# A change to a kernel

A Trainium2 kernel in raw Bass. Each change is traced through the code before it is run; then its result is given, and at the end why.

## The inputs

The reference program's inputs, by name, type and shape:

~~~text
x: float32 [128, 128, 256]
adj: int32 [128, 128, 128]
L0_gnn_W_fc: float32 [32, 256]
L0_gnn_W_attn: float32 [1, 64]
L1_gnn_attn_w: float32 [3, 512]
L1_gnn_attn_b: float32 [3]
L1_gnn_W1: float32 [3, 256, 1024]
L1_gnn_b1: float32 [3, 1024]
L1_gnn_W2: float32 [3, 1024, 256]
L1_gnn_b2: float32 [3, 256]
L1_gnn_g1: float32 [3, 256]
L1_gnn_beta1: float32 [3, 256]
L1_gnn_g2: float32 [3, 256]
L1_gnn_beta2: float32 [3, 256]
~~~

## The kernel

This version passes the check below. Parts that the changes do not touch are left out, as marked.

~~~python
from contextlib import ExitStack
import concourse.bass as bass
from concourse import mybir
ALU = mybir.AluOpType
ACT = mybir.ActivationFunctionType
AX = mybir.AxisListType.X
F32 = mybir.dt.float32
F32R = mybir.dt.float32r
BF16 = mybir.dt.bfloat16
I32 = mybir.dt.int32
P = 128
T = 4
# ... lines 13 to 18 left out
    def nth(self, unit, per=1, j=None):
        return unit * per + (per if j is None else j) + self.off * per
    def nth0(self, group, per=1, j=None):
        return group * per + (per if j is None else j) + self.off0 * per
def build(nc, x, adj, w_fc, w_attn0, attn_w, attn_b, w1, b1, w2, b2, g1, beta1, g2, beta2, out):
    B, N, D = x.shape
    L = w1.shape[0]
    F = w1.shape[2]
    O = w_fc.shape[0]
    K1 = D // P
    C = F // P
# ... lines 30 to 35 stand in the diff
        return n % PER // CH
    def group(n):
        return n // PER * CH + n % CH
    x_u = x.rearrange("(g t) n d -> g n t d", t=T)
    adj_u = adj.rearrange("(g t) n m -> g n t m", t=T)
    out_u = out.rearrange("(g t) n d -> g n t d", t=T)
    xs_u = nc.dram_tensor("x_scratch", (L * G, P, T, D), F32, kind="Internal").ap()
    r_u = nc.dram_tensor("r_scratch", (G, P, T, D), F32, kind="Internal").ap()
    m_u = nc.dram_tensor("m_scratch", (G, P, T, P // 2), I32, kind="Internal").ap()
    ctx = ExitStack()
    with ctx:
        def sb(name, shape, dt=F32):
            return ctx.enter_context(nc.sbuf_tensor(name, shape, dt))
        def sem(name):
            return ctx.enter_context(nc.semaphore(name))
# ... lines 51 to 57 left out
        g2_row = sb("g2_row", [P, L, D])
        beta2_row = sb("beta2_row", [P, L, D])
        aw_row = sb("aw_row", [P, L, 2 * D])
        ab_col = sb("ab_col", [P, L])
# ... lines 62 to 65 left out
        v_row = sb("v_row", [P, 2, D])
        ident = sb("ident", [P, P])
        ident_b = sb("ident_b", [P, P], BF16)
# ... lines 69 to 71 left out
        xb = [sb(f"xb{i}", [P, T, D]) for i in range(2)]
# ... lines 73 to 75 left out
        g_hi = sb("g_hi", [P, C, T * P], F32R)
        g_lo = sb("g_lo", [P, C, T * P], F32R)
        e1 = sb("e1", [P, T, P])
        e2 = sb("e2", [P, T, P])
        et = sb("et", [P, T, P])
        wfc = et[0:O, :, :].rearrange("p t m -> p (t m)")[:, 0:D]
        ub = sb("ub", [P, T, D])
# ... lines 83 to 92 stand in the diff
        rinv = sb("rinv", [P, T])
        st1 = sb("st1", [P, T, 6])
        mv1 = sb("mv1", [P, T, 2])
        ve1 = sb("ve1", [P, T])
        rs1 = sb("rs1", [P, T])
        st2 = sb("st2", [P, T, 6])
        mv2 = sb("mv2", [P, T, 2])
        ve2 = sb("ve2", [P, T])
        rs2 = sb("rs2", [P, T])
        xin = [sb(f"xin{i}", [P, T, D]) for i in range(2)]
        h0 = [sb(f"h0_{i}", [P, T, D]) for i in range(2)]
        elu_e = vb
        elu_r = sb("elu_r", [P, T, D])
        et0 = sb("et0", [P, T, P])
        m0 = sb("m0", [P, T, P], BF16)
        dots0 = sb("dots0", [P, 2, T])
        small0 = sb("small0", [P, 5, T])
        cc0 = sb("cc0", [P, 2, T])
# ... lines 111 to 113 left out
        mv3 = sb("mv3", [P, T, 2])
        ve3 = sb("ve3", [P, T])
        rs3 = sb("rs3", [P, T])
        nm3 = sb("nm3", [P, T])
        st4 = sb("st4", [P, T, 6])
        mv4 = sb("mv4", [P, T, 2])
        ve4 = sb("ve4", [P, T])
        rs4 = sb("rs4", [P, T])
        nm4 = sb("nm4", [P, T])
# ... lines 123 to 131 stand in the diff
        zeroed = sem("zeroed")
        ident_ready = sem("ident_ready")
# ... lines 134 to 139 left out
        adj_in = sem("adj_in")
        x_in = sem("x_in")
        y_out = sem("y_out")
        r_in = sem("r_in")
        m_in = sem("m_in")
# ... lines 145 to 150 stand in the diff
        dots_ready = sem("dots_ready")
        scores_ready = sem("scores_ready")
        max_steps = sem("max_steps")
        cc_ready = sem("cc_ready")
        e12_ready = sem("e12_ready")
        e_ready = sem("e_ready")
        rinv_ready = sem("rinv_ready")
        et_ps = sem("et_ps")
        et_ready = sem("et_ready")
        agg_done = sem("agg_done")
        u_done = sem("u_done")
        st1_ready = sem("st1_ready")
        mv1_ready = sem("mv1_ready")
        ve1_ready = sem("ve1_ready")
        rs1_ready = sem("rs1_ready")
        z_ready = sem("z_ready")
        h_scaled = sem("h_scaled")
        h_ready = sem("h_ready")
        zt_ps = sem("zt_ps")
        zt_hi_ready = sem("zt_hi_ready")
        zt_lo_ready = sem("zt_lo_ready")
        ff1_done = sem("ff1_done")
# ... lines 173 to 178 stand in the diff
        mv2_ready = sem("mv2_ready")
        ve2_ready = sem("ve2_ready")
        rs2_ready = sem("rs2_ready")
        z2_ready = sem("z2_ready")
        xo_scaled = sem("xo_scaled")
        xo_shifted = sem("xo_shifted")
        xo_ready = sem("xo_ready")
        masks0_ready = sem("masks0_ready")
        dots0_ready = sem("dots0_ready")
        scores0_ready = sem("scores0_ready")
        max0_steps = sem("max0_steps")
        cc0_ready = sem("cc0_ready")
        e12_0_ready = sem("e12_0_ready")
        e0_ready = sem("e0_ready")
        rinv0_ready = sem("rinv0_ready")
        et0_ps = sem("et0_ps")
        et0_ready = sem("et0_ready")
        agg0_done = sem("agg0_done")
        elu_parts = sem("elu_parts")
        elu_sum = sem("elu_sum")
        x1_ready = sem("x1_ready")
        st3_ready = sem("st3_ready")
        mv3_ready = sem("mv3_ready")
        ve3_ready = sem("ve3_ready")
        rs3_ready = sem("rs3_ready")
        nm3_ready = sem("nm3_ready")
        x_made = sem("x_made")
        st4_ready = sem("st4_ready")
        mv4_ready = sem("mv4_ready")
        ve4_ready = sem("ve4_ready")
        rs4_ready = sem("rs4_ready")
        nm4_ready = sem("nm4_ready")
        h0_ready = sem("h0_ready")
# ... lines 212 to 221 stand in the diff
        def middle(s):
# ... lines 223 to 245 stand in the diff
        def _(sp):
            def spread(v):
# ... lines 248 to 272 left out
                    sp.dma_start(raw2[l % 2][k][:, :, :], w2[l].rearrange("(c p) d -> p c d", p=P)[
                        :, k * HC:(k + 1) * HC, :]).then_inc(w_in[l], 16)
# ... lines 275 to 285 stand in the diff
                    sp.dma_start(m1[(s + 3) % 2][:, :, :].bitcast(I32), pick(m_u, st, group(s + 3))).then_inc(m_in, 16)
                    if layer(s + 3) == 0 and (group(s + 3) < CH or group(s + 3) == G - 1):
                        sp.wait_ge(h_out, 16 * st.nth0(group(s + 3)))
                    if live(s + 1):
# ... lines 290 to 323 stand in the diff
            sp.wait_ge(h_out, 16 * G)
            sp.wait_ge(m_out, 16 * G)
        @block.tensor
        def _(pe):
# ... lines 328 to 332 left out
            for l in range(L):
                pe.wait_ge(w_in[l], 16 * 2 * K1)
                for c in range(C):
                    for k in range(K1):
                        mm = pe.matmul(ps_u[0][:, l * C + c:l * C + c + 1],
                                       raw1[l % 2][k].rearrange("p t d -> p (t d)")[:, c * P:(c + 1) * P],
                                       beta1_col[:, l, k:k + 1], start=(k == 0), stop=(k == K1 - 1))
                mm.then_inc(b1_ps, 1)
            pe.wait_ge(b1_ready, 1)
# ... lines 342 to 356 stand in the diff
                    pe.matmul(ps_u[t // 2][:, t % 2 * D:(t % 2 + 1) * D], weights[:, t, :], rows[:, t, :],
# ... lines 358 to 363 stand in the diff
                        return
# ... lines 365 to 398 stand in the diff
                    if late(s - 1) is not None:
                        pe.wait_ge(elu_parts, st.nth0(late(s - 1)))
                    if live(s):
                        pe.wait_ge(zt_lo_ready, st.nth(s))
                    aggregate(et, xb[(s + 1) % 2], agg_done)
                hidden(1)
# ... lines 405 to 417 stand in the diff
                    pe.wait_ge(z_ready, st.nth(s + 1))
                    for k in range(K1):
                        for t in range(T):
# ... lines 421 to 448 stand in the diff
            for l in range(L):
                act.wait_ge(const_in, 16 * 12)
                act.wait_ge(w_in[l], 16 * 2 * K1)
                for k in range(K1):
                    act.activation(w1_hi[:, l, k, :], raw1[l % 2][k].rearrange("p t d -> p (t d)"), ACT.Copy,
                                   scale=g1_col[:, l, k:k + 1]).then_inc(w_hi_ready, 1)
                    act.activation(w2_hi[:, l, k * HC:(k + 1) * HC, :], raw2[l % 2][k][:, :, :],
# ... lines 456 to 464 stand in the diff
            def norm_relu(dst, src, rs, nm):
                for t in range(T):
                    a = act.activation(dst[:, t, :], src[:, t, :], ACT.Relu, bias=nm[:, t:t + 1], scale=rs[:, t:t + 1])
# ... lines 468 to 486 stand in the diff
                        a = act.activation(zt_hi[:, k, :], ps_u[k][:, :], ACT.Copy)
# ... lines 488 to 501 stand in the diff
                        src = ps_u[t // 2][:, t % 2 * D:(t % 2 + 1) * D]
                        act.activation(elu_e[:, t, :], src, ACT.Exp, scale=rinv0[:, t:t + 1])
                        a = act.activation(elu_r[:, t, :], src, ACT.Relu, scale=rinv0[:, t:t + 1])
                    a.then_inc(elu_parts, 1)
                if live(s + 2):
                    act.wait_ge(et_ps, st.nth(s + 2))
# ... lines 508 to 526 stand in the diff
            done = [0]
            def link(ins):
                done[0] += 1
                ins.then_inc(pro, 1)
                dve.wait_ge(pro, done[0])
# ... lines 532 to 536 left out
            for l in range(L):
                dve.wait_ge(w_in[l], 16 * 2 * K1)
                for k in range(K1):
                    dve.wait_ge(w_hi_ready, 2 * (K1 * l + k) + 1)
                    dve.scalar_tensor_tensor(out=w1_lo[:, l, k, :], in0=raw1[l % 2][k].rearrange("p t d -> p (t d)"),
                                             scalar=g1_col[:, l, k:k + 1], in1=w1_hi[:, l, k, :].bitcast(F32),
                                             op0=ALU.mult, op1=ALU.subtract).then_inc(w_ready, 1)
                    dve.wait_ge(w_hi_ready, 2 * (K1 * l + k) + 2)
                    dve.tensor_tensor(w2_lo[:, l, k * HC:(k + 1) * HC, :], raw2[l % 2][k][:, :, :],
                                      w2_hi[:, l, k * HC:(k + 1) * HC, :].bitcast(F32),
                                      ALU.subtract).then_inc(w_ready, 1)
# ... lines 548 to 555 stand in the diff
                    dve.tensor_scalar(sm[:, 1, :], dot[:, 0, :], per_head, None, ALU.add).then_inc(steps_sem, 1)
                dve.wait_ge(steps_sem, nth(u, 3, 1))
                dve.tensor_tensor(sm[:, 2, :], sm[:, 0, :], sm[:, 1, :], ALU.add).then_inc(steps_sem, 1)
                dve.wait_ge(steps_sem, nth(u, 3, 2))
                dve.scalar_tensor_tensor(out=sm[:, 3, :], in0=sm[:, 2, :], scalar=SLOPE, in1=sm[:, 2, :],
                                         op0=ALU.mult, op1=ALU.max).then_inc(steps_sem, 1)
                dve.wait_ge(steps_sem, nth(u, 3, 3))
                dve.tensor_tensor(cols[:, 0, :], sm[:, 1, :], sm[:, 3, :], ALU.subtract)
                dve.scalar_tensor_tensor(out=cols[:, 1, :], in0=sm[:, 1, :], scalar=SLOPE, in1=sm[:, 3, :],
                                         op0=ALU.mult, op1=ALU.subtract).then_inc(ready, 1)
# ... lines 566 to 573 left out
            def row_dots(nth, u, dot, rows, vec, ready):
                for t in range(T):
                    for j in range(2):
                        if t:
                            dve.wait_ge(ready, nth(u, 2 * T, 2 * t + j - 1))
                        dve.tensor_tensor_reduce(junk[:, j, :], rows[:, t, :], vec(j), 1.0, 0.0,
                                                 ALU.mult, ALU.add, dot[:, j, t:t + 1]).then_inc(ready, 1)
            def statistics(rows, st_t, ready):
                for t in range(T):
                    ins = dve.bn_stats(st_t[:, t, :], rows[:, t, :])
                ins.then_inc(ready, 1)
            def variance(nth, u, st_t, mv, ve, mv_ready, ve_ready):
                for t in range(T):
                    ins = dve.bn_aggr(mv[:, t, :], st_t[:, t, :])
# ... lines 588 to 644 stand in the diff
                    dve.wait_ge(scores_ready, st.nth(s + 2))
# ... lines 646 to 670 stand in the diff
                                             in0=elu_e.rearrange("p t d -> p (t d)"), scalar=1.0,
# ... lines 672 to 718 stand in the diff
            pool.memset(ident[:, :], 0.0).then_inc(zeroed, 1)
            pool.memset(ident_b[:, :], 0.0).then_inc(zeroed, 1)
            pool.wait_ge(zeroed, 2)
            for m in (ident, ident_b):
# ... lines 723 to 728 left out
            def all_graphs(row):
                return row.unsqueeze(1).to_broadcast((P, T, D))
            def take_waits():
                pool.tensor_tensor(spare[:, :], neg_half[:, 0:1], neg_half[:, 0:1], ALU.mult)
            def inverse_root(value, ve, rs, ve_ready, rs_ready):
                pool.wait_ge(ve_ready, value)
                pool.tensor_tensor(rs[:, :], ve[:, :], neg_half[:, :], ALU.pow).then_inc(rs_ready, 1)
# ... lines 736 to 760 stand in the diff
                    if live(s - 1):
                        pool.wait_ge(v_done, st.nth(s - 1, 2))
                    h = hb[(s + 1) % 2]
# ... lines 764 to 771 stand in the diff
                    if v0:
                        pool.wait_ge(scores0_ready, st.nth0(v0 - 1))
                    take_waits()
                    pool.tensor_scalar(m0[:, :, :], adj_i[:, :, :], 0.0, -BIG,
                                       ALU.is_equal, ALU.mult).then_inc(masks0_ready, 1)
                    pool.wait_ge(masks0_ready, st.nth0(v0))
                    pool.tensor_tensor(adj_i[:, :, :], adj_i[:, :, :], eye_i[:, :].unsqueeze(1).to_broadcast((P, T, P)),
                                       ALU.add).then_inc(masks_sum, 1)
                    pool.wait_ge(masks_sum, st.nth0(v0))
                    if v0:
                        pool.wait_ge(m_out, 16 * st.nth0(v0 - 1))
# ... lines 783 to 788 stand in the diff
def kernel(**inputs):
# ... lines 790 to 803 left out
~~~

## The check

Each version is built for the chip and then run in the instruction-level simulator with its race detector on. The run must end, and the outputs must be finite and agree with the reference within bounds. A version can fail by a data race, a semaphore race, a deadlock, NaN or inf, wrong values, a read of memory that it has not written, or a refusal by the build. The simulator fills memory that was never written with NaN and refuses most reads of bytes that still belong to an earlier tile.

## Change 1, to the kernel above

~~~diff
--- before.py
+++ after.py
@@ -30,6 +30,7 @@
     G = B // T
     CH = 8
     PER = L * CH
+    FILL = 7
     U = L * G
     assert N == P and K1 == 2 and C == 8 and L == 3 and G % CH == 0
     def layer(n):
@@ -83,10 +84,11 @@
         vb = sb("vb", [P, T, D])
         xo = sb("xo", [P, T, D])
         adj_i = sb("adj_i", [P, T, P], I32)
+        g_full = adj_i.rearrange("p t m -> p (t m)").bitcast(F32)
         m1 = [sb(f"m1_{i}", [P, T, P], BF16) for i in range(2)]
         m_new = sb("m_new", [P, T, P], BF16)
         dots = [sb(f"dots_{i}", [P, 2, T]) for i in range(2)]
-        junk = e2.rearrange("p t m -> p (t m)").rearrange("p (j d) -> p j d", j=2)
+        junk = ub
         small = sb("small", [P, 5, T])
         cc = sb("cc", [P, 2, T])
         rsum = sb("rsum", [P, T])
@@ -123,9 +125,11 @@
         HC = C // 2
         raw1 = [xb, [ub, vb]]
         raw2 = [hb, [xo, elu_r]]
-        bank = [ctx.enter_context(nc.psum_tensor(f"bank{i}", [P, 512], F32)) for i in range(5)]
-        ps_y = bank[3:5]
+        bank = [ctx.enter_context(nc.psum_tensor(f"bank{i}", [P, 512], F32)) for i in range(4)]
+        ps_y = bank[2:4]
+        turn = [0, 1, 2, 3, 0, 2, 1, 3]
         ps_s = ctx.enter_context(nc.psum_tensor("ps_s", [P, T * P], F32))
+        ps_s0 = ctx.enter_context(nc.psum_tensor("ps_s0", [P, T * P], F32))
         ps_u = [ctx.enter_context(nc.psum_tensor(f"ps_u{i}", [P, 512], F32)) for i in range(2)]
         const_in = sem("const_in")
         w_in = [sem(f"w_in{l}") for l in range(L)]
@@ -145,6 +149,7 @@
         m_out = sem("m_out")
         h_out = sem("h_out")
         xin_in = sem("xin_in")
+        xr_in = sem("xr_in")
         r_out = sem("r_out")
         masks_sum = sem("masks_sum")
         masks_ready = sem("masks_ready")
@@ -173,6 +178,7 @@
         g_hi_ready = sem("g_hi_ready")
         gelu_done = sem("gelu_done")
         g_lo_ready = sem("g_lo_ready")
+        g_lo_pool = sem("g_lo_pool")
         ff2_done = sem("ff2_done")
         v_done = sem("v_done")
         st2_ready = sem("st2_ready")
@@ -212,10 +218,10 @@
         def live(u):
             return 0 <= u < U
         def early_step(v):
-            return v - 6 if v < CH else 2 + L * (v - CH)
-        stage_of = {early_step(v) + j: {} for v in range(G) for j in range(3)}
+            return v - FILL if v < CH else 2 + L * (v - CH)
+        stage_of = {early_step(v) + j: {} for v in range(G) for j in range(4)}
         for v in range(G):
-            for j in range(3):
+            for j in range(4):
                 stage_of[early_step(v) + j][j] = v
         def early(s):
             return stage_of.get(s, {}).get(0)
@@ -223,23 +229,31 @@
             return stage_of.get(s, {}).get(1)
         def late(s):
             return stage_of.get(s, {}).get(2)
-        def slot(v):
-            return v % 2 if v < CH else 0
-        def before(v):
-            return next((w for w in range(v - 1, -1, -1) if slot(w) == slot(v)), None)
+        def end(s):
+            return stage_of.get(s, {}).get(3)
+        def residual_x(v):
+            return xin[1] if v < CH else xin[0]
+        def made(v):
+            return xin[1] if v < CH else h0[v % 2]
+        POOL_LOW = (2, 5)
+        def low_done(eng, st, s, c):
+            own = [b for b in range(c + 1) if b in POOL_LOW]
+            eng.wait_ge(g_lo_ready, st.nth(s, C - len(POOL_LOW), c + 1 - len(own)))
+            if own:
+                eng.wait_ge(g_lo_pool, st.nth(s, len(POOL_LOW), len(own)))
         def pick(units, st, u):
             if isinstance(st.off, int):
                 return units[u]
             return units[bass.ds(st.off0 + u, 1)].rearrange("o n t d -> (o n) t d")
         def steps(eng, body):
-            for s in range(-6, PER):
+            for s in range(-FILL, PER):
                 body(Step(s))
             n = G // CH - 2
             with eng.Fori(0, n) as i:
                 i = nc.s_assert_within(i, 0, n - 1, skip_runtime_bounds_check_because="the loop ends before n")
                 for s in range(PER, 2 * PER):
                     body(Step(s, i * PER, i * CH))
-            for s in range(U - PER, U + 1):
+            for s in range(U - PER, U + 2):
                 body(Step(s))
         block = ctx.enter_context(nc.Block())
         @block.sync
@@ -275,11 +289,13 @@
             sp.wait_ge(w_hi_ready, 2 * K1 * L)
             def body(st):
                 s = st.s
-                v = early(s)
-                if v is not None:
-                    if v:
-                        sp.wait_ge(masks_ready, st.nth0(v - 1))
-                    sp.dma_start(adj_i[:, :, :], pick(adj_u, st, v)).then_inc(adj_in, 16)
+                v0, v2, v3 = early(s), late(s), end(s)
+                if v0 is not None:
+                    if v0 > CH:
+                        sp.wait_ge(x1_ready, st.nth0(v0 - 1))
+                    elif v0:
+                        sp.wait_ge(h0_ready, st.nth0(v0 - 1))
+                    sp.dma_start(xin[0][:, :, :], pick(x_u, st, v0)).then_inc(xin_in, 16)
                 if live(s + 3):
                     if live(s + 2):
                         sp.wait_ge(scores_ready, st.nth(s + 2))
@@ -290,34 +306,36 @@
                         sp.wait_ge(u_done, st.nth(s + 1))
                     sp.dma_start(xb[(s + 3) % 2][:, :, :],
                                  pick(xs_u, st, layer(s + 3) * G + group(s + 3))).then_inc(x_in, 16)
-                if live(s - 1):
-                    sp.wait_ge(xo_ready, st.nth(s - 1))
-                    l, g = layer(s - 1), group(s - 1)
+                if live(s - 2):
+                    if s >= PER and live(s + 4) and layer(s + 4) == 0 and group(s + 4) % CH == CH - 1:
+                        sp.wait_ge(h_out, 16 * st.nth0(group(s + 4)))
+                    sp.wait_ge(xo_ready, st.nth(s - 2))
+                    l, g = layer(s - 2), group(s - 2)
                     dst = pick(out_u, st, g) if l == L - 1 else pick(xs_u, st, (l + 1) * G + g)
                     sp.dma_start(dst, xo[:, :, :]).then_inc(y_out, 16)
-                if live(s) and layer(s) == L - 1:
-                    sp.dma_start(xin[1][:, :, :], pick(r_u, st, group(s))).then_inc(r_in, 16)
-                v = late(s)
-                if v is not None:
-                    sp.wait_ge(x1_ready, st.nth0(v))
-                    sp.dma_start(pick(r_u, st, v), elu_r[:, :, :]).then_inc(r_out, 16)
-                v = early(s)
-                if v is not None:
-                    if v and v <= CH:
-                        sp.wait_ge(st4_ready, st.nth0(v - 1))
-                    if before(v) is not None:
-                        sp.wait_ge(x1_ready, st.nth0(before(v)))
-                    sp.dma_start(xin[slot(v)][:, :, :], pick(x_u, st, v)).then_inc(xin_in, 16)
-                v = early(s)
-                if v is not None:
-                    sp.wait_ge(masks_ready, st.nth0(v))
-                    sp.dma_start(pick(m_u, st, v), m_new[:, :, :].bitcast(I32)).then_inc(m_out, 16)
-                v = late(s)
-                if v is not None:
-                    sp.wait_ge(r_out, 16 * st.nth0(v))
-                    sp.wait_ge(m_out, 16 * st.nth0(v))
-                    sp.wait_ge(x_made, st.nth0(v))
-                    sp.dma_start(pick(xs_u, st, v), h0[slot(v)][:, :, :]).then_inc(h_out, 16)
+                if live(s - 1) and layer(s - 1) == L - 1:
+                    sp.dma_start(xin[1][:, :, :], pick(r_u, st, group(s - 1))).then_inc(r_in, 16)
+                if v0 is not None:
+                    if live(s):
+                        sp.wait_ge(g_lo_pool, st.nth(s, 2))
+                    if v0:
+                        sp.wait_ge(masks_ready, st.nth0(v0 - 1))
+                    sp.dma_start(adj_i[:, :, :], pick(adj_u, st, v0)).then_inc(adj_in, 16)
+                if v3 is not None:
+                    sp.wait_ge(r_out, 16 * st.nth0(v3))
+                    sp.wait_ge(m_out, 16 * st.nth0(v3))
+                    sp.wait_ge(x_made, st.nth0(v3))
+                    sp.dma_start(pick(xs_u, st, v3), made(v3)[:, :, :]).then_inc(h_out, 16)
+                if v2 is not None and v2 < CH:
+                    if v2:
+                        sp.wait_ge(h_out, 16 * st.nth0(v2 - 1))
+                    sp.dma_start(xin[1][:, :, :], pick(x_u, st, v2)).then_inc(xr_in, 16)
+                if v0 is not None:
+                    sp.wait_ge(masks_ready, st.nth0(v0))
+                    sp.dma_start(pick(m_u, st, v0), m_new[:, :, :].bitcast(I32)).then_inc(m_out, 16)
+                if v2 is not None:
+                    sp.wait_ge(x1_ready, st.nth0(v2))
+                    sp.dma_start(pick(r_u, st, v2), elu_r[:, :, :]).then_inc(r_out, 16)
             steps(sp, body)
             sp.wait_ge(y_out, 16 * U)
             sp.wait_ge(r_out, 16 * G)
@@ -342,15 +360,20 @@
             pe.wait_ge(w_ready, 2 * K1 * L)
             pe.wait_ge(w_hi_ready, 2 * K1 * L)
             pe.wait_ge(ident_ready, 2)
-            def score_rows(mask, dot, done):
-                for t in range(T):
-                    pe.matmul(ps_s[:, t * P:(t + 1) * P], dot[:, 1, t:t + 1].to_broadcast((P, P)), ident[:, :],
+            def score_rows(scores, mask, dot, done):
+                for t in range(T):
+                    pe.matmul(scores[:, t * P:(t + 1) * P], dot[:, 1, t:t + 1].to_broadcast((P, P)), ident[:, :],
                               is_transpose=True, start=(t == 0), stop=True, skip_group_check=True)
-                pe.matmul(ps_s[:, :], ident_b[:, :], mask.rearrange("p t m -> p (t m)"),
+                pe.matmul(scores[:, :], ident_b[:, :], mask.rearrange("p t m -> p (t m)"),
                           start=False, stop=True, skip_group_check=True).then_inc(done, 1)
-            def turn_weights(done):
-                for t in range(T):
-                    mm = pe.transpose(ps_s[:, t * P:(t + 1) * P], e1[:, t, :], ident[:, :])
+            def bank_read(st, s, c):
+                if c in POOL_LOW:
+                    pe.wait_ge(gelu_done, st.nth(s, C, c + 1))
+                else:
+                    pe.wait_ge(g_lo_ready, st.nth(s, C - 2, c + 1 - sum(b < c for b in POOL_LOW)))
+            def turn_weights(dst, done):
+                for t in range(T):
+                    mm = pe.transpose(dst[:, t * P:(t + 1) * P], e1[:, t, :], ident[:, :])
                 mm.then_inc(done, 1)
             def aggregate(weights, rows, done):
                 for t in range(T):
@@ -358,6 +381,7 @@
                               start=True, stop=True).then_inc(done, 1)
             def body(st):
                 s = st.s
+                v1, v2 = middle(s), late(s)
                 l = layer(s)
                 def hidden(c):
                     if not live(s):
@@ -365,34 +389,33 @@
                     if c == 0:
                         pe.wait_ge(zt_hi_ready, st.nth(s))
                         pe.wait_ge(zt_lo_ready, st.nth(s))
-                    if c in (3, 4) and live(s - 1):
-                        pe.wait_ge(v_done, st.nth(s - 1, 2, c - 2))
-                    if c >= 5:
-                        pe.wait_ge(g_lo_ready, st.nth(s, C, c - 4))
+                    if bank[turn[c]] in ps_y and c < 4 and live(s - 1):
+                        pe.wait_ge(v_done, st.nth(s - 1, 2, turn[c] - 1))
+                    if c >= 4:
+                        bank_read(st, s, turn[:4].index(turn[c]))
                     n = 0
                     for k in range(K1):
                         for w, z in ((w1_hi, zt_hi), (w1_hi, zt_lo), (w1_lo, zt_hi)):
-                            mm = pe.matmul(bank[c % 5][:, :], w[:, l, k, c * P:(c + 1) * P], z[:, k, :],
+                            mm = pe.matmul(bank[turn[c]][:, :], w[:, l, k, c * P:(c + 1) * P], z[:, k, :],
                                            start=(n == 0), stop=(n == 3 * K1 - 1))
                             n += 1
                     mm.then_inc(ff1_done, 1)
                 def second(r):
                     if not live(s):
                         return
+                    if r in (0, 2):
+                        bank_read(st, s, 5 if r == 0 else 7)
                     for c in range(C):
                         if r == 0:
-                            pe.wait_ge(g_lo_ready, st.nth(s, C, max(c + 1, 4)))
-                        if r == 2 and c == 0:
-                            pe.wait_ge(g_lo_ready, st.nth(s, C))
+                            low_done(pe, st, s, c)
                         y = ps_y[r // 2][:, r % 2 * D:(r % 2 + 1) * D]
                         for n, (g, w) in enumerate(((g_hi, w2_hi), (g_hi, w2_lo), (g_lo, w2_hi))):
                             mm = pe.matmul(y, g[:, c, r * P:(r + 1) * P], w[:, l, c, :],
                                            start=(c == 0 and n == 0), stop=(c == C - 1 and n == 2))
                     mm.then_inc(ff2_done, 1)
-                v2 = late(s)
                 if v2 is not None:
                     pe.wait_ge(e0_ready, st.nth0(v2))
-                    turn_weights(et0_ps)
+                    turn_weights(ps_s0, et0_ps)
                 hidden(0)
                 if live(s + 1):
                     pe.wait_ge(et_ready, st.nth(s + 1))
@@ -405,13 +428,15 @@
                 if live(s + 2):
                     pe.wait_ge(dots_ready, st.nth(s + 2, 2 * T))
                     pe.wait_ge(m_in, 16 * st.nth(s + 2))
-                    if v2 is not None:
-                        pe.wait_ge(et0_ready, st.nth0(v2))
-                    elif middle(s - 1) is not None:
-                        pe.wait_ge(e12_0_ready, st.nth0(middle(s - 1)))
                     if live(s + 1):
                         pe.wait_ge(et_ready, st.nth(s + 1))
-                    score_rows(m1[s % 2][:, :, :], dots[s % 2], scores_ready)
+                    score_rows(ps_s, m1[s % 2][:, :, :], dots[s % 2], scores_ready)
+                if v1 is not None:
+                    pe.wait_ge(dots0_ready, st.nth0(v1, 2 * T))
+                    pe.wait_ge(masks0_ready, st.nth0(v1))
+                    if v1:
+                        pe.wait_ge(et0_ready, st.nth0(v1 - 1))
+                    score_rows(ps_s0, m0[:, :, :], dots0, scores0_ready)
                 for c in range(2, C):
                     hidden(c)
                 if live(s + 1):
@@ -421,28 +446,19 @@
                             mm = pe.transpose(ps_u[k][:, t * P:(t + 1) * P], ub[:, t, k * P:(k + 1) * P], ident[:, :])
                     mm.then_inc(zt_ps, 1)
                 second(0)
-                second(1)
                 if v2 is not None:
                     pe.wait_ge(et0_ready, st.nth0(v2))
                     if live(s + 1):
                         pe.wait_ge(zt_lo_ready, st.nth(s + 1))
                     elif late(s - 1) is not None:
                         pe.wait_ge(elu_parts, st.nth0(late(s - 1)))
-                    aggregate(et0, h0[slot(v2)], agg0_done)
+                    aggregate(et0, h0[v2 % 2], agg0_done)
+                second(1)
                 second(2)
                 if live(s + 2):
                     pe.wait_ge(e_ready, st.nth(s + 2))
-                    turn_weights(et_ps)
+                    turn_weights(ps_s, et_ps)
                 second(3)
-                v1 = middle(s)
-                if v1 is not None:
-                    pe.wait_ge(dots0_ready, st.nth0(v1, 2 * T))
-                    pe.wait_ge(masks0_ready, st.nth0(v1))
-                    if live(s + 2):
-                        pe.wait_ge(et_ready, st.nth(s + 2))
-                    elif v2 is not None:
-                        pe.wait_ge(et0_ready, st.nth0(v2))
-                    score_rows(m0[:, :, :], dots0, scores0_ready)
             steps(pe, body)
         @block.scalar
         def _(act):
@@ -456,9 +472,9 @@
                                    ACT.Copy).then_inc(w_hi_ready, 1)
             act.wait_ge(w_ready, 2 * K1 * L)
             act.wait_ge(b1_ready, 1)
-            def exps(cols):
-                for t in range(T):
-                    src = ps_s[:, t * P:(t + 1) * P]
+            def exps(scores, cols):
+                for t in range(T):
+                    src = scores[:, t * P:(t + 1) * P]
                     act.activation(e1[:, t, :], src, ACT.Exp, bias=cols[:, 0, t:t + 1])
                     a = act.activation(e2[:, t, :], src, ACT.Exp, bias=cols[:, 1, t:t + 1], scale=SLOPE)
                 return a
@@ -468,19 +484,28 @@
                 return a
             def body(st):
                 s = st.s
-                v0, v1, v2 = early(s), middle(s), late(s)
+                v0, v1, v2, v3 = early(s), middle(s), late(s), end(s)
                 if v2 is not None:
                     act.wait_ge(et0_ps, st.nth0(v2))
                     if v2:
                         act.wait_ge(agg0_done, st.nth0(v2 - 1, T))
-                    act.activation(et0.rearrange("p t m -> p (t m)"), ps_s[:, :], ACT.Copy).then_inc(et0_ready, 1)
+                    act.activation(et0.rearrange("p t m -> p (t m)"), ps_s0[:, :], ACT.Copy).then_inc(et0_ready, 1)
                 if live(s):
                     for c in range(C):
                         act.wait_ge(ff1_done, st.nth(s, C, c + 1))
+                        block_in = bank[turn[c]][:, :]
                         bias = b1_eff[:, layer(s), c:c + 1]
-                        act.activation(g_hi[:, c, :], bank[c % 5][:, :], ACT.Gelu, bias=bias).then_inc(g_hi_ready, 1)
-                        act.wait_ge(g_hi_ready, st.nth(s, C, c + 1))
-                        act.activation(bank[c % 5][:, :], bank[c % 5][:, :], ACT.Gelu, bias=bias).then_inc(gelu_done, 1)
+                        act.activation(g_hi[:, c, :], block_in, ACT.Gelu, bias=bias).then_inc(g_hi_ready, 1)
+                        if c not in POOL_LOW:
+                            act.wait_ge(g_hi_ready, st.nth(s, C, c + 1))
+                            full = block_in
+                        else:
+                            full = g_full
+                            if c == POOL_LOW[0] and early(s - 1) is not None:
+                                act.wait_ge(masks_ready, st.nth0(early(s - 1)))
+                            elif c == POOL_LOW[1]:
+                                act.wait_ge(g_lo_pool, st.nth(s, 2, 1))
+                        act.activation(full, block_in, ACT.Gelu, bias=bias).then_inc(gelu_done, 1)
                 if live(s + 1):
                     act.wait_ge(zt_ps, st.nth(s + 1))
                     for k in range(K1):
@@ -488,14 +513,24 @@
                     a.then_inc(zt_hi_ready, 1)
                 if live(s + 2):
                     act.wait_ge(cc_ready, st.nth(s + 2))
-                    exps(cc).then_inc(e12_ready, 1)
+                    exps(ps_s, cc).then_inc(e12_ready, 1)
+                if v3 is not None:
+                    act.wait_ge(nm3_ready, st.nth0(v3))
+                    norm_relu(made(v3), elu_r, rs3, nm3).then_inc(x_made, 1)
+                if v0 is not None:
+                    act.wait_ge(nm4_ready, st.nth0(v0))
+                    if v0 >= 2:
+                        act.wait_ge(agg0_done, st.nth0(v0 - 2, T))
+                    if v0 >= CH + 2:
+                        act.wait_ge(h_out, 16 * st.nth0(v0 - 2))
+                    norm_relu(h0[v0 % 2], xin[0], rs4, nm4).then_inc(h0_ready, 1)
                 if v2 is not None:
                     act.wait_ge(rinv0_ready, st.nth0(v2))
                     if v2:
                         act.wait_ge(r_out, 16 * st.nth0(v2 - 1))
                         act.wait_ge(x_made, st.nth0(v2 - 1))
                     if live(s - 1):
-                        act.wait_ge(xo_scaled, st.nth(s - 1))
+                        act.wait_ge(z2_ready, st.nth(s - 1))
                     for t in range(T):
                         if t % 2 == 0:
                             act.wait_ge(agg0_done, st.nth0(v2, T, t + 2))
@@ -508,19 +543,11 @@
                     if live(s + 1):
                         act.wait_ge(agg_done, st.nth(s + 1, T))
                     act.activation(et.rearrange("p t m -> p (t m)"), ps_s[:, :], ACT.Copy).then_inc(et_ready, 1)
-                if v2 is not None:
-                    act.wait_ge(nm3_ready, st.nth0(v2))
-                    norm_relu(h0[slot(v2)], elu_r, rs3, nm3).then_inc(x_made, 1)
                 if v1 is not None:
                     act.wait_ge(cc0_ready, st.nth0(v1))
                     if live(s + 2):
                         act.wait_ge(et_ps, st.nth(s + 2))
-                    exps(cc0).then_inc(e12_0_ready, 1)
-                if v0 is not None:
-                    act.wait_ge(nm4_ready, st.nth0(v0))
-                    if before(v0) is not None:
-                        act.wait_ge(h_out, 16 * st.nth0(before(v0)))
-                    norm_relu(h0[slot(v0)], xin[slot(v0)], rs4, nm4).then_inc(h0_ready, 1)
+                    exps(ps_s0, cc0).then_inc(e12_0_ready, 1)
             steps(act, body)
         @block.vector
         def _(dve):
@@ -548,8 +575,8 @@
             dve.wait_ge(b1_ps, L)
             dve.tensor_tensor(b1_eff.rearrange("p l c -> p (l c)"), ps_u[0][:, 0:L * C],
                               b1_col.rearrange("p l c -> p (l c)"), ALU.add).then_inc(b1_ready, 1)
-            def branch_biases(nth, u, sm, dot, cols, per_head, steps_sem, ready):
-                dve.tensor_reduce(sm[:, 0, :], ps_s.rearrange("p (t m) -> p t m", t=T), AX, ALU.max)
+            def branch_biases(nth, u, scores, sm, dot, cols, per_head, steps_sem, ready):
+                dve.tensor_reduce(sm[:, 0, :], scores.rearrange("p (t m) -> p t m", t=T), AX, ALU.max)
                 if per_head is None:
                     dve.tensor_copy(sm[:, 1, :], dot[:, 0, :]).then_inc(steps_sem, 1)
                 else:
@@ -588,57 +615,50 @@
                 ins.then_inc(mv_ready, 1)
                 dve.wait_ge(mv_ready, nth(u))
                 dve.tensor_scalar(ve[:, :], mv[:, :, 1], EPS, None, ALU.add).then_inc(ve_ready, 1)
-            def normalise(rows, mv, rs, ready):
-                for t in range(T):
-                    ins = dve.tensor_scalar(rows[:, t, :], rows[:, t, :], mv[:, t, 0:1], rs[:, t:t + 1],
+            def normalise(dst, rows, mv, rs, ready):
+                for t in range(T):
+                    ins = dve.tensor_scalar(dst[:, t, :], rows[:, t, :], mv[:, t, 0:1], rs[:, t:t + 1],
                                             ALU.subtract, ALU.mult)
                 ins.then_inc(ready, 1)
             def body(st):
                 s = st.s
-                v0, v1, v2 = early(s), middle(s), late(s)
+                v0, v1, v2, v3 = early(s), middle(s), late(s), end(s)
                 def g_low(c):
-                    if not live(s):
-                        return
-                    dve.wait_ge(gelu_done, st.nth(s, C, c + 1))
-                    dve.tensor_tensor(g_lo[:, c, :], bank[c % 5][:, :], g_hi[:, c, :].bitcast(F32),
-                                      ALU.subtract).then_inc(g_lo_ready, 1)
-                def residual(half):
-                    if live(s + 1):
-                        if half == 0 and live(s):
-                            dve.wait_ge(h_ready, st.nth(s))
-                            dve.wait_ge(zt_ps, st.nth(s))
-                        dve.wait_ge(agg_done, st.nth(s + 1, T, 2 * half + 2))
-                        for t in range(2 * half, 2 * half + 2):
-                            ins = dve.scalar_tensor_tensor(
-                                out=ub[:, t, :], in0=ps_u[t // 2][:, t % 2 * D:(t % 2 + 1) * D],
-                                scalar=rinv[:, t:t + 1], in1=xb[(s + 1) % 2][:, t, :], op0=ALU.mult, op1=ALU.add)
-                        if half:
-                            ins.then_inc(u_done, 1)
+                    if live(s) and c not in POOL_LOW:
+                        dve.wait_ge(gelu_done, st.nth(s, C, c + 1))
+                        dve.tensor_tensor(g_lo[:, c, :], bank[turn[c]][:, :], g_hi[:, c, :].bitcast(F32),
+                                          ALU.subtract).then_inc(g_lo_ready, 1)
                 if live(s - 1):
                     dve.wait_ge(h_ready, st.nth(s - 1))
                     if live(s - 2):
-                        dve.wait_ge(xo_scaled, st.nth(s - 2))
+                        dve.wait_ge(z2_ready, st.nth(s - 2))
                     if late(s - 1) is not None:
                         dve.wait_ge(x1_ready, st.nth0(late(s - 1)))
                     for r in range(2):
                         dve.wait_ge(ff2_done, st.nth(s - 1, T, 2 * r + 2))
                         dve.tensor_tensor(vb[:, 2 * r:2 * r + 2, :], ps_y[r].rearrange("p (t d) -> p t d", d=D),
                                           hb[(s - 1) % 2][:, 2 * r:2 * r + 2, :], ALU.add).then_inc(v_done, 1)
-                    dve.wait_ge(v_done, st.nth(s - 1, 2))
-                    statistics(vb, st2, st2_ready)
-                    dve.wait_ge(st2_ready, st.nth(s - 1))
                 g_low(0)
-                residual(0)
-                g_low(1)
-                residual(1)
-                if live(s - 1):
-                    variance(st.nth, s - 1, st2, mv2, ve2, mv2_ready, ve2_ready)
-                g_low(2)
                 if live(s + 1):
+                    dve.wait_ge(rinv_ready, st.nth(s + 1))
+                    if live(s):
+                        dve.wait_ge(h_ready, st.nth(s))
+                        dve.wait_ge(zt_ps, st.nth(s))
+                    if live(s + 2):
+                        dve.wait_ge(dots_ready, st.nth(s + 2, 2 * T))
+                    if early(s - 1) is not None:
+                        dve.wait_ge(dots0_ready, st.nth0(early(s - 1), 2 * T))
+                    for t in range(T):
+                        if t % 2 == 0:
+                            dve.wait_ge(agg_done, st.nth(s + 1, T, t + 2))
+                        ins = dve.scalar_tensor_tensor(
+                            out=ub[:, t, :], in0=ps_u[t // 2][:, t % 2 * D:(t % 2 + 1) * D],
+                            scalar=rinv[:, t:t + 1], in1=xb[(s + 1) % 2][:, t, :], op0=ALU.mult, op1=ALU.add)
+                    ins.then_inc(u_done, 1)
                     dve.wait_ge(u_done, st.nth(s + 1))
                     statistics(ub, st1, st1_ready)
                     dve.wait_ge(st1_ready, st.nth(s + 1))
-                g_low(3)
+                g_low(1)
                 if live(s + 1):
                     variance(st.nth, s + 1, st1, mv1, ve1, mv1_ready, ve1_ready)
                 if live(s + 2):
@@ -646,25 +666,58 @@
                     if live(s + 1):
                         dve.wait_ge(e12_ready, st.nth(s + 1))
                     l2 = layer(s + 2)
-                    branch_biases(st.nth, s + 2, small, dots[s % 2], cc, ab_col[:, l2:l2 + 1], max_steps, cc_ready)
+                    branch_biases(st.nth, s + 2, ps_s, small, dots[s % 2], cc, ab_col[:, l2:l2 + 1], max_steps, cc_ready)
+                g_low(3)
+                if live(s + 1):
+                    dve.wait_ge(rs1_ready, st.nth(s + 1))
+                    normalise(ub, ub, mv1, rs1, z_ready)
                 g_low(4)
                 if live(s - 1):
-                    dve.wait_ge(rs2_ready, st.nth(s - 1))
-                    normalise(vb, mv2, rs2, z2_ready)
-                g_low(5)
-                if live(s + 1):
-                    dve.wait_ge(rs1_ready, st.nth(s + 1))
-                    normalise(ub, mv1, rs1, z_ready)
+                    dve.wait_ge(v_done, st.nth(s - 1, 2))
+                    statistics(vb, st2, st2_ready)
+                    dve.wait_ge(st2_ready, st.nth(s - 1))
                 g_low(6)
+                if live(s - 1):
+                    variance(st.nth, s - 1, st2, mv2, ve2, mv2_ready, ve2_ready)
                 g_low(7)
+                if v3 is not None:
+                    dve.wait_ge(rs3_ready, st.nth0(v3))
+                    dve.scalar_tensor_tensor(out=nm3[:, :], in0=mv3[:, :, 0], scalar=-1.0, in1=rs3[:, :],
+                                             op0=ALU.mult, op1=ALU.mult).then_inc(nm3_ready, 1)
                 if live(s + 1):
                     dve.wait_ge(zt_hi_ready, st.nth(s + 1))
                     for k in range(K1):
                         ins = dve.tensor_tensor(zt_lo[:, k, :], ps_u[k][:, :], zt_hi[:, k, :].bitcast(F32),
                                                 ALU.subtract)
                     ins.then_inc(zt_lo_ready, 1)
+                if live(s - 1):
+                    dve.wait_ge(rs2_ready, st.nth(s - 1))
+                    if live(s - 2):
+                        dve.wait_ge(y_out, 16 * st.nth(s - 2))
+                    normalise(xo, vb, mv2, rs2, z2_ready)
+                if v0 is not None:
+                    dve.wait_ge(xin_in, 16 * st.nth0(v0))
+                    statistics(xin[0], st4, st4_ready)
+                    dve.wait_ge(st4_ready, st.nth0(v0))
                 if live(s + 2):
                     weights(st.nth, s + 2, rsum, rinv, e12_ready, e_ready, rinv_ready)
+                if v0 is not None:
+                    variance(st.nth0, v0, st4, mv4, ve4, mv4_ready, ve4_ready)
+                if v1 is not None:
+                    dve.wait_ge(scores0_ready, st.nth0(v1))
+                    branch_biases(st.nth0, v1, ps_s0, small0, dots0, cc0, None, max0_steps, cc0_ready)
+                if live(s + 3):
+                    dve.wait_ge(x_in, 16 * st.nth(s + 3))
+                    if live(s + 1):
+                        dve.wait_ge(h_scaled, st.nth(s + 1))
+                        dve.wait_ge(zt_ps, st.nth(s + 1))
+                    l3 = layer(s + 3)
+                    row_dots(st.nth, s + 3, dots[(s + 3) % 2], xb[(s + 3) % 2],
+                             lambda j: aw_row[:, l3, j * D:(j + 1) * D], dots_ready)
+                if v0 is not None:
+                    dve.wait_ge(rs4_ready, st.nth0(v0))
+                    dve.scalar_tensor_tensor(out=nm4[:, :], in0=mv4[:, :, 0], scalar=-1.0, in1=rs4[:, :],
+                                             op0=ALU.mult, op1=ALU.mult).then_inc(nm4_ready, 1)
                 if v2 is not None:
                     dve.wait_ge(elu_parts, st.nth0(v2))
                     dve.scalar_tensor_tensor(out=elu_e.rearrange("p t d -> p (t d)"),
@@ -672,47 +725,24 @@
                                              in1=elu_r.rearrange("p t d -> p (t d)"),
                                              op0=ALU.min, op1=ALU.add).then_inc(elu_sum, 1)
                     dve.wait_ge(elu_sum, st.nth0(v2))
+                    if v2 < CH:
+                        dve.wait_ge(xr_in, 16 * st.nth0(v2))
                     dve.scalar_tensor_tensor(out=elu_r.rearrange("p t d -> p (t d)"),
                                              in0=elu_e.rearrange("p t d -> p (t d)"), scalar=-1.0,
-                                             in1=xin[slot(v2)].rearrange("p t d -> p (t d)"),
+                                             in1=residual_x(v2).rearrange("p t d -> p (t d)"),
                                              op0=ALU.add, op1=ALU.add).then_inc(x1_ready, 1)
                     dve.wait_ge(x1_ready, st.nth0(v2))
                     statistics(elu_r, st3, st3_ready)
-                if v0 is not None:
-                    dve.wait_ge(xin_in, 16 * st.nth0(v0))
-                    if v2 is not None:
-                        dve.wait_ge(st3_ready, st.nth0(v2))
-                    statistics(xin[slot(v0)], st4, st4_ready)
-                    dve.wait_ge(st4_ready, st.nth0(v0))
-                elif v2 is not None:
                     dve.wait_ge(st3_ready, st.nth0(v2))
-                if live(s + 3):
-                    dve.wait_ge(x_in, 16 * st.nth(s + 3))
-                    l3 = layer(s + 3)
-                    row_dots(st.nth, s + 3, dots[(s + 3) % 2], xb[(s + 3) % 2],
-                             lambda j: aw_row[:, l3, j * D:(j + 1) * D], dots_ready)
-                elif v0 is not None or v2 is not None:
                     dve.tensor_copy(small0[:, 4, :], neg_half[:, :])
-                if v2 is not None:
                     variance(st.nth0, v2, st3, mv3, ve3, mv3_ready, ve3_ready)
-                if v0 is not None:
-                    variance(st.nth0, v0, st4, mv4, ve4, mv4_ready, ve4_ready)
-                if v1 is not None:
-                    dve.wait_ge(scores0_ready, st.nth0(v1))
-                    branch_biases(st.nth0, v1, small0, dots0, cc0, None, max0_steps, cc0_ready)
-                if v2 is not None:
-                    dve.wait_ge(rs3_ready, st.nth0(v2))
-                    dve.scalar_tensor_tensor(out=nm3[:, :], in0=mv3[:, :, 0], scalar=-1.0, in1=rs3[:, :],
-                                             op0=ALU.mult, op1=ALU.mult).then_inc(nm3_ready, 1)
-                if v0 is not None:
-                    dve.wait_ge(rs4_ready, st.nth0(v0))
-                    dve.scalar_tensor_tensor(out=nm4[:, :], in0=mv4[:, :, 0], scalar=-1.0, in1=rs4[:, :],
-                                             op0=ALU.mult, op1=ALU.mult).then_inc(nm4_ready, 1)
                 if v1 is not None:
                     weights(st.nth0, v1, rsum0, rinv0, e12_0_ready, e0_ready, rinv0_ready)
                 if v0 is not None:
                     dve.wait_ge(h0_ready, st.nth0(v0))
-                    row_dots(st.nth0, v0, dots0, h0[slot(v0)], lambda j: v_row[:, j, :], dots0_ready)
+                    if live(s + 3):
+                        dve.wait_ge(dots_ready, st.nth(s + 3, 2 * T))
+                    row_dots(st.nth0, v0, dots0, h0[v0 % 2], lambda j: v_row[:, j, :], dots0_ready)
             steps(dve, body)
         @block.gpsimd
         def _(pool):
@@ -736,25 +766,28 @@
             def body(st):
                 s = st.s
                 v0, v2 = early(s), late(s)
-                if live(s - 1):
-                    inverse_root(st.nth(s - 1), ve2, rs2, ve2_ready, rs2_ready)
-                if live(s + 1):
-                    inverse_root(st.nth(s + 1), ve1, rs1, ve1_ready, rs1_ready)
-                if live(s - 1):
-                    l = layer(s - 1)
+                if live(s - 2):
+                    l = layer(s - 2)
                     last = l == L - 1
-                    pool.wait_ge(z2_ready, st.nth(s - 1))
-                    if live(s - 2):
-                        pool.wait_ge(y_out, 16 * st.nth(s - 2))
-                    pool.tensor_tensor(xo[:, :, :], vb[:, :, :], all_graphs(g2_row[:, l, :]),
+                    pool.wait_ge(z2_ready, st.nth(s - 2))
+                    pool.tensor_tensor(xo[:, :, :], xo[:, :, :], all_graphs(g2_row[:, l, :]),
                                        ALU.mult).then_inc(xo_scaled, 1)
-                    pool.wait_ge(xo_scaled, st.nth(s - 1))
+                    pool.wait_ge(xo_scaled, st.nth(s - 2))
                     pool.tensor_tensor(xo[:, :, :], xo[:, :, :], all_graphs(beta2_row[:, l, :]),
                                        ALU.add).then_inc(xo_shifted if last else xo_ready, 1)
                     if last:
-                        pool.wait_ge(xo_shifted, st.nth0(group(s - 1)))
-                        pool.wait_ge(r_in, 16 * st.nth0(group(s - 1)))
+                        pool.wait_ge(xo_shifted, st.nth0(group(s - 2)))
+                        pool.wait_ge(r_in, 16 * st.nth0(group(s - 2)))
                         pool.tensor_tensor(xo[:, :, :], xo[:, :, :], xin[1][:, :, :], ALU.add).then_inc(xo_ready, 1)
+                if live(s + 1):
+                    inverse_root(st.nth(s + 1), ve1, rs1, ve1_ready, rs1_ready)
+                if live(s):
+                    for c in POOL_LOW:
+                        pool.wait_ge(gelu_done, st.nth(s, C, c + 1))
+                        pool.tensor_tensor(g_lo[:, c, :], g_full, g_hi[:, c, :].bitcast(F32),
+                                           ALU.subtract).then_inc(g_lo_pool, 1)
+                if live(s - 1):
+                    inverse_root(st.nth(s - 1), ve2, rs2, ve2_ready, rs2_ready)
                 if live(s + 1):
                     l = layer(s + 1)
                     pool.wait_ge(z_ready, st.nth(s + 1))
@@ -764,8 +797,6 @@
                     pool.tensor_tensor(h[:, :, :], ub[:, :, :], all_graphs(g1_row[:, l, :]), ALU.mult).then_inc(h_scaled, 1)
                     pool.wait_ge(h_scaled, st.nth(s + 1))
                     pool.tensor_tensor(h[:, :, :], h[:, :, :], all_graphs(bb_row[:, l, :]), ALU.add).then_inc(h_ready, 1)
-                if v2 is not None:
-                    inverse_root(st.nth0(v2), ve3, rs3, ve3_ready, rs3_ready)
                 if v0 is not None:
                     inverse_root(st.nth0(v0), ve4, rs4, ve4_ready, rs4_ready)
                     pool.wait_ge(adj_in, 16 * st.nth0(v0))
@@ -783,6 +814,8 @@
                     take_waits()
                     pool.tensor_scalar(m_new[:, :, :], adj_i[:, :, :], 0.0, -BIG,
                                        ALU.is_le, ALU.mult).then_inc(masks_ready, 1)
+                if v2 is not None:
+                    inverse_root(st.nth0(v2), ve3, rs3, ve3_ready, rs3_ready)
             steps(pool, body)
 _INS = ["x", "adj", "L0_gnn_W_fc", "L0_gnn_W_attn", "L1_gnn_attn_w", "L1_gnn_attn_b", "L1_gnn_W1", "L1_gnn_b1",
         "L1_gnn_W2", "L1_gnn_b2", "L1_gnn_g1", "L1_gnn_beta1", "L1_gnn_g2", "L1_gnn_beta2"]
~~~

### Trace

1. Hunks in order.
 - `FILL = 7`; the early pipeline gets a fourth stage, `end`.
 - `g_full` aliases `adj_i`; `junk` becomes `ub`.
 - PSUM: four `bank`s, `turn`, and a separate `ps_s0`.
 - New semaphores `xr_in` and `g_lo_pool`.
 - `early_step` changes; `residual_x`, `made`, `POOL_LOW` and `low_done` are new; `slot` and `before` go.
 - SP: DMAs and waits are reordered, and output moves to s-2.
 - PE: `bank_read`, `turn`, and scores into `ps_s0`.
 - ACT: `full` is the bank or `g_full`; `made` is written in `end`; the h0 waits change.
 - DVE: reordered, and `normalise` writes `xo`.
 - Pool: subtracts blocks 2 and 5, and works on `xo` in place.

2. PSUM space and bank reuse. The banks are 4 + 1 + 1 + 2 = 8, which fits. `turn` is 0,1,2,3,0,2,1,3.
 - Block 4 (bank 0) waits g_lo count 1, which is block 0.
 - Block 5 (bank 2) follows block 2, a Pool block, and waits `gelu_done` 3. ACT is then done with that bank, since Pool reads SBUF.
 - Block 6 waits count 2 (block 1).
 - Block 7 waits 4-1 = 3 (block 3, as DVE runs 0,1,3,4,6,7).
 - `second(0)` waits `gelu_done` 6; `second(2)` waits count 6.
 - Blocks 2 and 3 wait `v_done` 1 and 2 of s-1.
 All close.

3. Can `g_full` collide with the adjacency? ACT block 2 waits `masks_ready` of `early(s - 1)`. The adjacency DMA waits `g_lo_pool` at 2 for unit s. Block 5 waits `g_lo_pool` at 1. Block 2 of the next unit follows its `ff1_done`, and PE reached that only after `low_done` of the previous unit. Ordered. Pool's operands are all in SBUF, so the Trainium skill's bar on GPSIMD touching PSUM (the PSUM page) is not met.

4. `junk = ub`: are its writes ordered with other users of `ub`? Row dots wait `h_scaled` and `zt_ps` of s+1, so Pool and PE have read `ub`. The residual waits `dots_ready` and `dots0_ready`. The second family of dots waits the first. In the fill steps, `scores0_ready` orders successive dots. Closed.

5. `ps_s0`, `e1`, `e2`. Scores for v1 wait `et0_ready` of v1-1. The transposes wait `e0_ready`. ACT's `exps` for s+2 follows its own `et0_ps` wait, and `exps(ps_s0, cc0)` waits `et_ps`. Ordered.

6. Is there a cycle of waits? Take step -5: v0=2, v1=1, v2=0. ACT's early norm waits `agg0_done` of 0. PE issues that after scores for v1, which need the dots and masks of step -6 and `et0_ready` of 0 from ACT's start. DVE's `nm4` needs Pool's rs4, reached without v2. `elu_parts` follows `h0_ready` on ACT, and DVE waits it after `nm4`. In a steady step, DVE's `y_out` of s-2 needs SP after `xo_ready` of s-2, and Pool makes that at the step's start. No cycle appears.

7. `vb`, `xo`, `xin`. ACT writes `elu_e` (that is `vb`) after `z2_ready` of s-1, and DVE rewrites `vb` after `x1_ready`. `xo` is written after `y_out`. `xin[0]` is reloaded after `h0_ready` or `x1_ready` of v0-1. `xin[1]` is reloaded after `h_out` of v2-1. The first `r_in` comes at step 17, and `h_out` of 7 was waited at step 4. Closed.

8. `h0` and `h_out` beyond v=7. `made(v)` is `h0[v % 2]`, and ACT has `act.wait_ge(h_out, 16 * st.nth0(v0 - 2))` for v0 >= 10. Early steps are v=8: 2, v=9: 5, v=10: 8; end steps are 5, 8, 11. In step 8 ACT first makes `x_made` for 9, then waits `h_out` >= 16*9 = 144 for the store of 8. SP needs only `x_made`, `r_out` and `m_out` of 9 before issuing the store of 9, which adds 16 more to `h_out`.

9. Does anything make the store of 8 complete before that of 9 is issued? SP's `h_out` waits in `body` are:
 - the load of layer 0 with `group < CH` (last at step 4), or with group G-1 (step U-20);
 - `v2 < CH` (last v2=7, step 2);
 - `s >= PER`.
 None falls in steps 5 to 8. ACT's `h_out` wait comes after the `x_made` that releases SP, so it does not hold the store of 9 back. No `h_out` wait keeps the two stores from being in flight together on one semaphore while a wait asks for the first one's total. The Trainium skill's DMA page names this case: a wait can pass because the later DMA's early engine completions fill the count, and DMAs on one queue are not ordered. The removed code waited `before(v0)`, and its next store was released only after that wait. Here 144 could be met by increments of both stores, if no other wait orders them. That would be a semaphore race, and the same pair recurs for every later v0.

10. Is the scratch read ordered at the end? G-2 is stored at U-25 (early U-28, end three steps on). Its load is in step U-21 (unit U-18). The load's condition names only groups below CH and G-1. The `s >= PER` wait at U-21 stands after the load in the body. ACT's last wait, at v0=G-1, covers G-3. Inside the loop, group 14 loads at step 27 and is covered by ACT at v0=16, step 26; for G-2 there is no v0=G. So the store and load of `xs_u` group G-2 have no `h_out` wait between them: if no other wait orders them, a DRAM data race, later in the run.

11. Remaining places. `r_u` and `m_u` are waited by SP in `end`. `rs3` and `nm3` are rewritten after `elu_parts`, which follows `x_made` on ACT. `rs4` and `nm4` follow `h0_ready`. The tail to U+1 covers `live(s - 2)`. All close.

12. Weighing. Two suspected faults share one root: the `h_out` wait moved from v0-1 to v0-2. The semaphore race would be met first, at step 8, and would recur; the load of G-2 without an `h_out` wait comes near the end. In an ordinary run the earlier store has had three steps to land, so values would likely be right, and a detector that counts one queue's increments as ordered would miss the first fault. The forecast is a semaphore race on `h_out`, with the data race on `xs_u` as the next candidate.

Verdict before the run: it fails with a semaphore race (chance of passing: 37 in 100).

### Result

The version passed the check.

## Why change 1 passed

A near version failed with a data race:

~~~text
RaceCondition: Single-core race (core 0)
READ(rinv) without proper synchronization with prior op WRITE(rinv) which is DVE instruction #7972, but this READ is only synchronized with DVE instructions through #7971.
Prior Instruction I-31166 : DVE Reciprocal wait:S[e_ready]>=96 out=[dt.float32@rinv_set:[[4, 128], [1, 4]]] in=[dt.float32@rsum_set:[[4, 128], [1, 4]]]  update:S[rinv_ready]++1
[cut]
~~~

From that version to this one:

~~~diff
--- before.py
+++ after.py
@@ -631,4 +631,8 @@
                 if live(s - 1):
                     dve.wait_ge(h_ready, st.nth(s - 1))
+                    if live(s - 2):
+                        dve.wait_ge(z2_ready, st.nth(s - 2))
+                    if late(s - 1) is not None:
+                        dve.wait_ge(x1_ready, st.nth0(late(s - 1)))
                     for r in range(2):
                         dve.wait_ge(ff2_done, st.nth(s - 1, T, 2 * r + 2))
@@ -637,4 +641,5 @@
                 g_low(0)
                 if live(s + 1):
+                    dve.wait_ge(rinv_ready, st.nth(s + 1))
                     if live(s):
                         dve.wait_ge(h_ready, st.nth(s))
~~~

The place that could most easily have broken is the residual, which reads `scalar=rinv[:, t:t + 1]` on DVE after `weights` wrote `rinv` on DVE. The deciding rule is on the VectorE skill page: queue order does not make a same-engine read-after-write safe, and a semaphore does.

In the old kernel no `rinv_ready` wait stood there. The `st2_ready` wait on `statistics(vb, ...)` came before `residual(0)`, after the Reciprocal in DVE order, and covered it. The change moves those statistics behind the residual.

In most steps the wait on `dots_ready` for s+2 still covers it, since those dots follow the previous step's `weights`. It stands under `if live(s + 2):`. With U = 96, step 94 reads `rinv` of unit 95, unit 96 is not live, and no early group is near.

The near version's message fits that step: the Reciprocal waits `e_ready` at 96, which is unit 95, and the read is synchronized only through #7971, one short of the write #7972. U = 96 is inferred from that count; the cut message does not name the reader, so the residual is the likely one. `dve.wait_ge(rinv_ready, st.nth(s + 1))` asks for the Reciprocal itself.

The trace in hindsight. No step visited `rinv`. Step 4 noted that the residual waits `dots_ready`, but not that this sits under `if live(s + 2):`. The removed order was not followed either: `dve.wait_ge(st2_ready, st.nth(s - 1))` used to precede the residual. Tracing step U-2 would have shown that only the new `rinv_ready` wait remains.

Step 7 credited `x1_ready` for rewriting `vb` and left out `z2_ready` of s-2, which orders the earlier normalise's read.

The forecast rested on steps 9 and 10. Their counts hold: the wait at step 8 asks for 144, and no `h_out` wait stands between the store of G-2 and its load. The DMA page warns of both cases where the two DMAs are in flight together. The checker reported neither. Neither was run on a chip. Step 12 itself named the detector's possible blindness to the first suspected fault, yet still forecast a report.

To carry over. When a reordering moves a same-engine wait past a reader, check every value that wait covered incidentally, and do so in the tail steps where guards such as `live(s + 2)` switch the substitute off.
